# A change to a kernel

A Trainium2 kernel in raw Bass. Each change is traced through the code before it is run; then its result is given, and at the end why.

## The inputs

From the reference program:

~~~python
kernel_name = 'mk_vit_tower_postln_d1_tok_img256_r4_991035'
~~~

The reference program's inputs, by name, type and shape:

~~~text
x: float32 [16, 3, 128, 128]
L0_tok_conv_w: float32 [64, 3, 16, 16]
L0_tok_conv_b: float32 [64]
L0_tok_ln_w: float32 [64]
L0_tok_ln_b: float32 [64]
L0_tok_qkv_w: float32 [192, 64]
L0_tok_qkv_b: float32 [192]
L0_tok_proj_w: float32 [64, 64]
L0_tok_proj_b: float32 [64]
L0_tok_ff_w1: float32 [256, 64]
L0_tok_ff_b1: float32 [256]
L0_tok_ff_w2: float32 [64, 256]
L0_tok_ff_b2: float32 [64]
L0_attn_Wq: float32 [64, 64]
L0_attn_bq: float32 [64]
L0_attn_Wk: float32 [64, 64]
L0_attn_bk: float32 [64]
L0_attn_Wv: float32 [64, 64]
L0_attn_bv: float32 [64]
L0_attn_beta: float32 [2]
L0_ffn_ln1_w: float32 [64]
L0_ffn_ln2_w: float32 [64]
L0_ffn_wq: float32 [64, 64]
L0_ffn_wk: float32 [32, 64]
L0_ffn_wv: float32 [32, 64]
L0_ffn_wo: float32 [64, 64]
L0_ffn_router_w: float32 [8, 64]
L0_ffn_w1: float32 [8, 170, 64]
L0_ffn_w2: float32 [8, 64, 170]
L0_ffn_w3: float32 [8, 170, 64]
~~~

## The kernel

This version passes the check below. Parts that the changes do not touch are left out, as marked.

~~~python
import math
from contextlib import ExitStack
import concourse.bass as bass
from concourse import mybir
ALU = mybir.AluOpType
ACT = mybir.ActivationFunctionType
AX = mybir.AxisListType.X
F32 = mybir.dt.float32
F32R = mybir.dt.float32r
BF16 = mybir.dt.bfloat16
P = 128
B, C, IMG, PATCH = 16, 3, 128, 16
GRID = IMG // PATCH
N = GRID * GRID
D = 64
HALF = 64
COLS = B * N * D // P
HC = COLS // 2
KCH = C * PATCH * PATCH // P
W8 = B // 2
HEADS, HD = 8, 8
SLOTS = HEADS // 2
FF = 256
FH, FHD, FKV = 4, 16, 2
NE, HID = 8, 170
REST = HID - P
PER_REST = P // REST
RESTS = -(-NE // PER_REST)
CH = RESTS + NE
UPBUF = 3
def experts_of(chunk):
    if chunk < RESTS:
        return range(chunk * PER_REST, min((chunk + 1) * PER_REST, NE))
    return range(chunk - RESTS, chunk - RESTS + 1)
DOWN_AT = [D * sum(len(experts_of(ch)) for ch in range(n)) for n in range(CH + 1)]
EPS = 1e-5
EPS_RMS = 1e-6
XW = 2 * COLS + D
PACK_A = dict(ident=P, conv_b=1, centring=P, pos=N, ln_w=1, ln_b=1, ln2=1)
PACK_B = dict(ff1=FF, ff1_b=2, ff2=2 * D, ff2_b=1, wq=P, wk=P, wv=P, proj=P, bq=2, bk=1, bv=1, bp=1,
              slot_mask=SLOTS, group_mask=2)
PACK_C = dict(aq=P, ak=P, av=P, abq=1, abk=1, abv=D, beta=2, cosines=2 * N,
              fq=P, fq_turned=P, fk=P, fk_turned=P, fv=2 * FKV * FHD, fo=P, router=NE, rope_cos=N, rope_sin=N,
              causal=2 * N, fhead_mask=FH // 2, rank=NE, ln1=1, pick=2 * NE)
PACK_D = dict(up=2 * CH * P)
PACK_E = dict(down=DOWN_AT[CH])
def width(pack):
    return sum(pack.values())
def columns(pack, name):
    at = 0
    for key, n in pack.items():
        if key == name:
            return slice(at, at + n)
        at += n
    raise KeyError(name)
def build(nc, x, pack_a, pack_b, pack_c, pack_d, pack_e, out):
    with ExitStack() as ctx:
        def sb(name, shape, dt=F32):
            return ctx.enter_context(nc.sbuf_tensor(name, shape, dt))
        made = {}
        def sem(name):
            if name not in made:
                made[name] = ctx.enter_context(nc.semaphore(name))
            return made[name]
        idle_bf = sb("idle_bf", [P, 512], BF16)
        PS = ctx.enter_context(nc.psum_tensor("PS", [P, 8, 512], F32))
        A = sb("pack_a_sb", [P, width(PACK_A)])
# ... lines 68 to 73 left out
        def a(name):
            return A[:, columns(PACK_A, name)]
        def b(name):
            return Bp[:, columns(PACK_B, name)]
        def c(name):
            return Cp[:, columns(PACK_C, name)]
# ... lines 80 to 101 left out
        h2 = sb("h2", [P, COLS])
# ... lines 103 to 107 left out
        r1 = sb("r1", [P, W8, HEADS])
        top = sb("top", [P, 2, HEADS])
        shifted = sb("shifted", [P, 2, COLS])
        probs = sb("probs", [P, 2, COLS])
# ... lines 112 to 118 left out
        on = s2[:, :].rearrange("q (w d) -> q w d", d=D)
# ... lines 120 to 159 left out
        CONSTS = (1.0, EPS, EPS_RMS, EPS_RMS * EPS)
        def const(value):
            n = CONSTS.index(value)
            return consts[:, n:n + 1]
        def tiles(t):
            return t[:, :].rearrange("q (t d) -> q t d", d=D)
        def half(t, g):
            return t[:, g * HC:(g + 1) * HC]
        def vo_part(h2, p, g):
            return vo[HALF * h2:HALF * h2 + HALF, p, 4 * g:4 * g + 4, :, h2, 0:HD]
        def vo3_part(h2, p, g):
            return vo3[HALF * h2:HALF * h2 + HALF, p, 4 * g:4 * g + 4, :, h2, 0:FHD]
        SCORE_BANKS = (6, 2)
        TURNED_BANKS = ((1, 6), (5, 2))
        UP_BANKS = (6, 3, 0)
        DOWN_BANKS = (5, 2, 3, 4, 0, 1, 5)
        LAST_BANKS = (2, 3)
        ROUTED_BANK = 7
        SPREAD_BANKS = (6, 7)
        FINAL_BANKS = (0, 1)
        ROUTE_FROM = 14
        CENTRED_BANKS = (6, 1)
# ... lines 182 to 199 left out
        def _(pe):
            mm, tp = nc.tensor.matmul, nc.tensor.transpose
            ident = a("ident")
            def stay_awake(n, bank, cols=512):
                for _ in range(n):
                    mm(PS[:, bank, 0:cols], idle_bf[:, 0:P], idle_bf[:, 0:cols], start=True, stop=True)
            def conv_products(k):
                pe.wait_ge(sem(f"x_loaded{k}"), 16)
                for g in range(2):
                    for s in range(2):
                        first = s * COLS + g * HC
                        m = mm(PS[HALF * s:HALF * s + HALF, 4 + g, 0:HC], x_sb[:, k, 2 * COLS:XW], x_sb[:, k, first:first + HC],
                               start=(k == 0), stop=(k == KCH - 1))
                    if k == KCH - 1:
                        m.then_inc(sem("conv_summed"), 1)
            def ffn_up(name, src, u_banks, g):
                pe.wait_ge(sem(name + "_in"), g + 1)
                for m in range(2):
                    for s in range(2):
                        r = slice(HALF * s, HALF * s + HALF)
                        t = mm(PS[:, u_banks[g] + s, m * HC:(m + 1) * HC], b("ff1")[r, m * P:(m + 1) * P],
                               src[r, g * HC:(g + 1) * HC], start=True, stop=True)
                t.then_inc(sem(name + "_up"), 1)
            def ffn_down(name):
                for g in range(2):
                    for m in range(2):
                        pe.wait_ge(sem(name + "_gelu"), 2 * g + m + 1)
                        for s in range(2):
                            r = slice(HALF * s, HALF * s + HALF)
                            t = mm(PS[r, 6 + g, 0:HC], b("ff2")[:, m * D:(m + 1) * D],
                                   hidden[:, m, s, g * HC:(g + 1) * HC], start=(m == 0), stop=(m == 1))
                    t.then_inc(sem(name + "_down"), 1)
            def values(src, w, wide, bank, g):
                for u in (2 * g, 2 * g + 1):
                    at = (u % 2) * 2 * wide
                    t = mm(PS[:, bank, at:at + 2 * wide], src[:, u * P:(u + 1) * P], w, start=True, stop=True)
                return t
            pe.wait_ge(sem("idle_made"), 1)
# ... lines 238 to 259 left out
            for g in range(2):
                ffn_up("ffn1", h0, (0, 2), g)
            ffn_down("ffn1")
            for g in range(2):
# ... lines 264 to 268 left out
            def scores1(w):
                if w % 4 == 0:
                    pe.wait_ge(sem("q1_act"), w // 4 + 1)
                    pe.wait_ge(sem("k1_act"), w // 4 + 1)
                    pe.wait_ge(sem("k1_dve"), 3 * (w // 4 + 1))
                if w >= 2:
                    pe.wait_ge(sem("att1_shifted"), w - 1)
                if w == 1:
                    pe.wait_ge(sem("q1_act"), 2)
                    pe.wait_ge(sem("kf_ready"), 2)
                for s in range(2):
                    r = slice(HALF * s, HALF * s + HALF)
                    t = mm(PS[:, SCORE_BANKS[w % 2] + s, 0:HC], q_groups[r, w].rearrange("q h n -> q (h n)"),
                           k_slots[r, w].rearrange("q h n -> q (h n)"), start=True, stop=True)
                t.then_inc(sem("att1_scores"), 1)
            def turn1(w):
                pe.wait_ge(sem("att1_shifted"), w + 1)
                if w >= 2:
                    pe.wait_ge(sem("att1_probs"), w - 1)
                for ch in range(4):
                    t = tp(PS[:, w % 2, ch * P:(ch + 1) * P], shifted[:, w % 2, ch * P:(ch + 1) * P], ident)
                t.then_inc(sem("att1_turned"), 1)
            def mix1(w):
                if w % 4 == 0:
                    pe.wait_ge(sem("v1_act"), w // 4 + 1)
                    pe.wait_ge(sem("v1_dve"), w // 4 + 1)
                pe.wait_ge(sem("att1_probs"), w + 1)
                wide = 2 * (HD + 1)
                for s in range(2):
                    r = slice(HALF * s, HALF * s + HALF)
                    for ch in range(4):
                        at = ((w % 4) * 4 + ch) * wide
                        col = (2 * s + ch % 2) * P + (ch // 2) * HALF
                        t = mm(PS[r, 4 + w // 4, at:at + wide], probs[:, w % 2, col:col + HALF],
                               vo[:, w % 2, (w // 2) * 2 + s, ch].rearrange("q e d -> q (e d)"), start=True, stop=True)
                t.then_inc(sem("att1_mixed"), 1)
            def mixed_to_features(name, bank, g):
                pe.wait_ge(sem(name + "_divided"), g + 1)
                for w in range(4 * g, 4 * g + 4):
                    for s in range(2):
                        r = slice(HALF * s, HALF * s + HALF)
                        t = mm(PS[r, bank, (w % 4) * N:(w % 4 + 1) * N], on[r, w, :], ident[r, r], start=True, stop=True)
                t.then_inc(sem(name + "_back"), 1)
            def project1(g):
                pe.wait_ge(sem("att1_ready"), g + 1)
                mm(PS[:, 2 + g, 0:HC], b("proj"), half(attended, g),
                   start=True, stop=True).then_inc(sem("proj_mm"), 1)
            pe.wait_ge(sem("vo_set"), 3)
            for w in range(W8):
                scores1(w)
                if w == 1:
                    stay_awake(2, 1)
                if w >= 1:
                    turn1(w - 1)
                if w >= 2:
                    mix1(w - 2)
            stay_awake(2, 6)
            turn1(W8 - 1)
            mix1(W8 - 2)
            mixed_to_features("att1", 0, 0)
            mix1(W8 - 1)
            project1(0)
            mixed_to_features("att1", 1, 1)
            stay_awake(1, 7)
            project1(1)
            ffn_up("ffn2", h2, (4, 0), 0)
            ffn_up("ffn2", h2, (4, 0), 1)
            ffn_down("ffn2")
            def turn2(g):
                pe.wait_ge(sem("att2_shifted"), g + 1)
                for u in (2 * g, 2 * g + 1):
                    t = tp(PS[:, 4 * g + 1, (u % 2) * P:(u % 2 + 1) * P], s2_shift[:, u * P:(u + 1) * P], ident)
                t.then_inc(sem("att2_turned"), 1)
            pe.wait_ge(sem("pack_c_loaded"), 16)
            for g in range(2):
                pe.wait_ge(sem("h3_ready"), g + 1)
                cols = slice(g * HC, (g + 1) * HC)
                mm(PS[:, 4 * g, 0:HC], c("aq"), h3[:, cols], start=True, stop=True).then_inc(sem("q2_mm"), 1)
                mm(PS[:, 4 * g + 1, 0:HC], c("ak"), h3[:, cols], start=True, stop=True).then_inc(sem("k2_mm"), 1)
            pe.wait_ge(sem("bias_made"), 2)
            for g in range(2):
                pe.wait_ge(sem("q2_act"), g + 1)
                mm(PS[:, 4 * g, 0:HC].rearrange("q (w n) -> q w n", n=N), ident, bias[:, :].unsqueeze(1).to_broadcast([P, 4, N]),
                   start=True, stop=True, skip_group_check=True)
                pe.wait_ge(sem("k2_dve"), g + 1)
                for w in range(4 * g, 4 * g + 4):
                    for s in range(2):
                        r = slice(HALF * s, HALF * s + HALF)
                        t = mm(PS[r, 4 * g, (w % 4) * N:(w % 4 + 1) * N], q2[r, w * N:(w + 1) * N],
                               k2[r, w * N:(w + 1) * N], start=False, stop=True, skip_group_check=True)
                t.then_inc(sem("att2_scores"), 1)
            turn2(0)
            pe.wait_ge(sem("v2_centred"), 2)
            for g in range(2):
                values(h3, c("av"), D, 4 * g + 2, g).then_inc(sem("v2_mm"), 1)
            turn2(1)
# ... lines 365 to 369 left out
            for g in range(2):
                pe.wait_ge(sem("v2_ready"), g + 1)
                pe.wait_ge(sem("att2_probs"), g + 1)
                for u in (2 * g, 2 * g + 1):
                    for s in range(2):
                        for p in range(2):
                            r = slice(HALF * p, HALF * p + HALF)
                            at = ((u % 2) * 2 + s) * (D + 1)
                            t = mm(PS[r, 4 * g + 2, at:at + D + 1], p2[r, u, s * HALF:(s + 1) * HALF],
                                   v2[r, 2 * u + s, :], start=True, stop=True)
                t.then_inc(sem("att2_mixed"), 1)
# ... lines 381 to 394 left out
            def scores3(g, hg):
# ... lines 396 to 402 left out
                for w in range(4 * g, 4 * g + 4):
                    for s in range(2):
                        rows = slice(HALF * s + 32 * hg, HALF * s + 32 * hg + 32)
                        t = mm(PS[HALF * s:HALF * s + HALF, 4 * g + hg, (w % 4) * P:(w % 4 + 1) * P],
                               q3[rows, w * N:(w + 1) * N], k3_heads[rows, w].rearrange("q h n -> q (h n)"),
                               start=False, stop=True, skip_group_check=True)
                t.then_inc(sem("att3_scores"), 1)
            def turn3(i):
                if i >= 2:
                    pe.wait_ge(sem("att3_probs"), i - 1)
                pe.wait_ge(sem("att3_shifted"), i + 1)
                for n in range(4):
                    t = tp(PS[:, 2 + 4 * (i % 2), n * P:(n + 1) * P], shifted[:, i % 2, n * P:(n + 1) * P], ident)
                t.then_inc(sem("att3_turned"), 1)
            def mix3(i):
# ... lines 418 to 420 left out
                pe.wait_ge(sem("att3_probs"), i + 1)
                wide = 2 * (FHD + 1)
                for w in range(4 * g, 4 * g + 4):
                    for s in range(2):
                        r = slice(HALF * s, HALF * s + HALF)
                        at = ((w % 4) * FKV + ch) * wide
                        t = mm(PS[r, 3 + 4 * g, at:at + wide],
                               probs[:, i % 2, (w % 4) * P + s * HALF:(w % 4) * P + (s + 1) * HALF],
                               vo3[:, w % 2, (w // 2) * 2 + s, ch].rearrange("q e d -> q (e d)"), start=True, stop=True)
                t.then_inc(sem("att3_mixed"), 1)
            def open3(g):
                mm(PS[:, 4 * g, 0:HC], ident, half(h4, g), start=True, stop=True, skip_group_check=True)
# ... lines 433 to 435 left out
            for g in range(2):
                values(h4f, c("fv"), FKV * FHD, 3 + 4 * g, g).then_inc(sem("v3_mm"), 1)
            turn3(0)
            scores3(1, 0)
# ... lines 440 to 448 left out
            mix3(3)
            mixed_to_features("att3", 2, 0)
            stay_awake(1, 3)
            mixed_to_features("att3", 6, 1)
# ... lines 453 to 467 left out
            def router_products():
                pe.wait_ge(sem("router_made"), 3)
                for t8 in range(8):
                    u, s = t8 // 2, t8 % 2
                    t = mm(PS[:, 2, t8 * 2 * NE:(t8 + 1) * 2 * NE], xf[:, s, u * P:(u + 1) * P],
                           router_parts[:, :, :].rearrange("q l e -> q (l e)"), start=True, stop=True)
                t.then_inc(sem("logits_mm"), 1)
            pe.wait_ge(sem("xf_ready0"), 2)
            pe.wait_ge(sem("up_split"), 1)
            for n in range(2 * CH):
# ... lines 478 to 484 left out
                for v in range(2):
# ... lines 486 to 488 left out
                    t.then_inc(sem("up_mm"), 1)
            def expert_down(e, bank, tok):
                pe.wait_ge(sem("hh_ready"), 2 * (RESTS + e + 1))
                for ch, at in ((RESTS + e, DOWN_AT[RESTS + e]), (e // PER_REST, DOWN_AT[e // PER_REST] + e % PER_REST * D)):
                    for s in range(2):
                        r = slice(HALF * s, HALF * s + HALF)
                        t = mm(PS[r, bank, tok], down_w[:, at:at + D], hh[:, ch, s, tok],
                               start=(ch == RESTS + e), stop=(ch < RESTS))
                t.then_inc(sem("down_mm"), 1)
            def routes_to_rows():
                pe.wait_ge(sem("route_split"), 1)
                for u in range(4):
                    t = mm(PS[0:4 * NE, ROUTED_BANK, u * P:(u + 1) * P], route_parts[:, u].rearrange("q l k -> q (l k)"), ident,
                           start=True, stop=True)
                t.then_inc(sem("routes_turned"), 1)
            def spread_routes(e):
                pe.wait_ge(sem("route_rows_made"), 1)
                if e >= 2:
                    pe.wait_ge(sem("routes_out"), e - 1)
                mm(PS[:, SPREAD_BANKS[e % 2], :], pick[:, e, :], route_rows[:, :], start=True, stop=True)\
                    .then_inc(sem("routes_spread"), 1)
# ... lines 510 to 541 left out
        def _(act):
            f = nc.scalar.activation
            def bring_table(func):
                f(table_use[:, :], const(1.0), func)
            def roots(name, dst, factor, eps):
                for g in range(2):
                    act.wait_ge(sem(name + "_sq_sum"), g + 1)
                    f(dst[:, 4 * g:4 * g + 4], sq_sums[:, 4 * g:4 * g + 4], ACT.Sqrt, scale=factor, bias=const(eps))\
                        .then_inc(sem(name + "_std"), 1)
            def squares_of(name, ready, count, src):
                for g in range(2):
                    act.wait_ge(sem(ready), count[g])
                    f(half(squares, g), half(src, g), ACT.Square).then_inc(sem(name + "_squared"), 1)
            def gelus(name, u_banks):
                for g in range(2):
                    act.wait_ge(sem(name + "_up"), g + 1)
                    for m in range(2):
                        f(hidden[:, m, :, g * HC:(g + 1) * HC],
                          PS[:, u_banks[g]:u_banks[g] + 2, m * HC:(m + 1) * HC],
                          ACT.Gelu_apprx_tanh, bias=b("ff1_b")[:, m:m + 1]).then_inc(sem(name + "_gelu"), 1)
# ... lines 562 to 576 left out
            def queries1(g):
                act.wait_ge(sem("q1_mm"), g + 1)
                for h in range(2):
                    t = f(q_groups[:, 4 * g:4 * g + 4, h, :], PS[:, 2 * g, 0:HC].rearrange("q (w n) -> q w n", n=N), ACT.Identity,
                          scale=b("group_mask")[:, h:h + 1], bias=b("bq")[:, h:h + 1])
                t.then_inc(sem("q1_act"), 1)
            def last_slot1(g):
                act.wait_ge(sem("kf_ready"), g + 1)
                f(k_slots[:, 4 * g:4 * g + 4, SLOTS - 1, :], half(kf, g).rearrange("q (w n) -> q w n", n=N), ACT.Copy,
                  scale=b("slot_mask")[:, SLOTS - 1:SLOTS]).then_inc(sem("k1_act"), 1)
            def values1(g):
                act.wait_ge(sem("v1_mm"), g + 1)
                src = PS[HALF:P, 4 + g, 0:HC].rearrange("q (t c e d) -> q t c e d", t=4, c=4, e=2)
                for h2_ in range(2):
                    t = f(vo_part(h2_, 1, g), src[:, :, :, h2_, :], ACT.Copy)
                t.then_inc(sem("v1_act"), 1)
            queries1(0)
            last_slot1(0)
            queries1(1)
            bring_table(ACT.Exp)
            act.wait_ge(sem("vo_set"), 3)
            values1(0)
            scale1 = float(HD) ** -0.5
            between = [last_slot1, values1]
            for w in range(W8):
                act.wait_ge(sem("att1_turned"), w + 1)
                if w >= 2:
                    act.wait_ge(sem("att1_mixed"), w - 1)
                f(probs[:, w % 2, :], PS[:, w % 2, :], ACT.Exp, scale=scale1).then_inc(sem("att1_probs"), 1)
                if w < len(between):
                    between[w](1)
            for g in range(2):
                act.wait_ge(sem("att1_back"), g + 1)
                f(half(attended, g), PS[:, g, 0:HC], ACT.Copy).then_inc(sem("att1_ready"), 1)
            gelus("ffn2", (4, 0))
            act.wait_ge(sem("bias_made"), 2)
            for g in range(2):
                act.wait_ge(sem("q2_mm"), g + 1)
                f(half(q2, g), PS[:, 4 * g, 0:HC], ACT.Identity, scale=float(D) ** -0.5, bias=q2_bias[:, :])\
                    .then_inc(sem("q2_act"), 1)
            for g in range(2):
                act.wait_ge(sem("att2_turned"), g + 1)
                f(p2[:, 2 * g:2 * g + 2, :], PS[:, 4 * g + 1, 0:HC].rearrange("q (u n) -> q u n", n=P),
                  ACT.Exp).then_inc(sem("att2_probs"), 1)
            bring_table(ACT.Sqrt)
            squares_of("ln1", "ln1_in", (1, 2), sum2)
            for g in range(2):
                at = slice(4 * g, 4 * g + 4)
                act.wait_ge(sem("ln1_sq_sum"), g + 1)
                f(std_rms[:, at], sq_sums[:, at], ACT.Sqrt, scale=(1.0 + EPS_RMS) / D, bias=const(EPS_RMS * EPS))\
                    .then_inc(sem("rms1_std"), 1)
            roots("ln1", std, 1.0 / D, EPS)
            for g in range(2):
                act.wait_ge(sem("h4_turned"), g + 1)
                f(half(h4f, g), PS[:, 4 * g, 0:HC], ACT.Copy, scale=c("ln1")).then_inc(sem("h4f_ready"), 1)
            bring_table(ACT.Exp)
            for g in range(2):
                act.wait_ge(sem("kr_ready"), g + 1)
                for h in range(2):
                    t = f(k3_heads[:, 4 * g:4 * g + 4, h, :], half(kr, g).rearrange("q (w n) -> q w n", n=N),
                          ACT.Copy, scale=c("fhead_mask")[:, h:h + 1])
                t.then_inc(sem("k3_ready"), 1)
            act.wait_ge(sem("vo_set"), 6)
            for g in range(2):
                act.wait_ge(sem("v3_mm"), g + 1)
                for h2_ in range(2):
                    for p in range(2):
                        src = PS[HALF * p:HALF * (p + 1), 3 + 4 * g, 0:P].rearrange(
                            "q (t c d) -> q t c d", t=4, c=FKV)
                        t = f(vo3_part(h2_, p, g), src, ACT.Copy)
                t.then_inc(sem("v3_ready"), 1)
            scale3 = float(FHD) ** -0.5
            for i in range(4):
                act.wait_ge(sem("att3_turned"), i + 1)
                if i >= 2:
                    act.wait_ge(sem("att3_mixed"), i - 1)
                f(probs[:, i % 2, :], PS[:, 2 + 4 * (i % 2), :], ACT.Exp, scale=scale3).then_inc(sem("att3_probs"), 1)
            bring_table(ACT.Sqrt)
            for g in range(2):
# ... lines 656 to 687 left out
        def _(pool):
# ... lines 689 to 695 left out
            g_.memset(vo[:, :, :, :, :, :], 0.0).then_inc(sem("vo_set"), 1)
            for h2_ in range(2):
                pool.wait_ge(sem("vo_set"), h2_ + 1)
                g_.memset(vo[HALF * h2_:HALF * h2_ + HALF, :, :, :, h2_, HD:HD + 1], 1.0).then_inc(sem("vo_set"), 1)
            pool.wait_ge(sem("vo_set"), 3)
            g_.memset(vo3[:, :, :, :, :, :], 0.0).then_inc(sem("vo_set"), 1)
            for h2_ in range(2):
                pool.wait_ge(sem("vo_set"), h2_ + 4)
                g_.memset(vo3[HALF * h2_:HALF * h2_ + HALF, :, :, :, h2_, FHD:FHD + 1], 1.0).then_inc(sem("vo_set"), 1)
            pool.wait_ge(sem("vo_set"), 6)
            pool.wait_ge(sem("pack_a_loaded"), 16)
            pool.wait_ge(sem("pack_c_loaded"), 16)
            g_.tensor_scalar(router_s[:, :], c("router"), a("ln2"), None, ALU.mult).then_inc(sem("router_made"), 1)
            pool.wait_ge(sem("router_made"), 1)
            g_.tensor_copy(router_parts[:, 0], router_s[:, :]).then_inc(sem("router_made"), 1)
# ... lines 711 to 713 left out
            g_.tensor_copy(causal_bf[:, :].rearrange("q (t n) -> q t n", t=4),
                           c("causal").unsqueeze(1).to_broadcast([P, 4, 2 * N])).then_inc(sem("masks_made"), 1)
            g_.tensor_copy(ident_bf[:, :], a("ident")).then_inc(sem("masks_made"), 1)
            for g in range(2):
                pool.wait_ge(sem("rope_q"), g + 1)
                g_.tensor_tensor(half(q3, g), half(rope[:, 2], g), half(rope[:, 3], g), ALU.add).then_inc(sem("q3_ready"), 1)
            g_.tensor_copy(pick[:, :, :].rearrange("k e (s d) -> k e s d", d=D),
                           c("pick")[0:4 * NE].rearrange("k (e s) -> k e s", s=2).unsqueeze(3).to_broadcast([4 * NE, NE, 2, D]))\
                .then_inc(sem("masks_made"), 1)
            pool.wait_ge(sem("consts_made"), 2)
# ... lines 724 to 726 left out
        def _(ve):
            v = nc.vector
            def block_sums(name, w, n):
                v.reduce_sum(means[:, 0:n], w.rearrange("q (n d) -> q n d", d=D), AX).then_inc(sem(name + "_sum"), 1)
            def less_means(name, w, n):
                blocks = w.rearrange("q (n d) -> q n d", d=D)
                ve.wait_ge(sem(name + "_sum"), 1)
                return v.scalar_tensor_tensor(out=blocks, in0=means[:, 0:n].unsqueeze(2).to_broadcast([P, n, D]),
                                              scalar=-1.0 / D, in1=blocks, op0=ALU.mult, op1=ALU.add)
            def centre(name, w, n):
                block_sums(name, w, n)
                return less_means(name, w, n)
            def sum_squares(name, g):
                ve.wait_ge(sem(name + "_squared"), g + 1)
                v.reduce_sum(sq_sums[:, 4 * g:4 * g + 4], tiles(squares)[:, 4 * g:4 * g + 4], AX)\
                    .then_inc(sem(name + "_sq_sum"), 1)
            def invert(name, g, dst, src):
                ts = slice(4 * g, 4 * g + 4)
                ve.wait_ge(sem(name + "_std"), g + 1)
                v.reciprocal(dst[:, ts], src[:, ts]).then_inc(sem(name + "_rstd"), 1)
            def scale(name, g, dst, src, by):
                ts = slice(4 * g, 4 * g + 4)
                ve.wait_ge(sem(name + "_rstd"), g + 1)
                return v.tensor_tensor(tiles(dst)[:, ts], tiles(src)[:, ts], by[:, ts].unsqueeze(2).to_broadcast([P, 4, D]),
                                       ALU.mult)
            ve.wait_ge(sem("pack_a_loaded"), 16)
            ve.wait_ge(sem("conv_summed"), 2)
            v.tensor_scalar(half(emb, 1), PS[:, 5, 0:HC], a("conv_b"), None, ALU.add).then_inc(sem("emb_ready1"), 1)
            v.tensor_scalar(pos_b[:, :], a("pos"), a("ln_b"), None, ALU.add).then_inc(sem("pos_b_made"), 1)
            for g in range(2):
                sum_squares("ln0", g)
            for g in range(2):
# ... lines 759 to 761 left out
                v.tensor_tensor(tiles(normed)[:, ts], PS[:, CENTRED_BANKS[g], 0:HC].rearrange("q (t d) -> q t d", d=D),
                                rstd[:, ts].unsqueeze(2).to_broadcast([P, 4, D]), ALU.mult).then_inc(sem("ln0_normed"), 1)
            ve.wait_ge(sem("pack_b_loaded"), 16)
            ve.wait_ge(sem("proj_bv"), 1)
            v.tensor_tensor(proj_bias[:, :], PS[:, 3, 0:1], b("bp"), ALU.add).then_inc(sem("proj_bias_made"), 1)
            ve.wait_ge(sem("pos_b_made"), 1)
            places = pos_b[:, :].unsqueeze(1).to_broadcast([P, W8 // 2, N])
            for g in range(2):
                ve.wait_ge(sem("emb_turned"), g + 1)
                v.scalar_tensor_tensor(out=half(h0, g).rearrange("q (w n) -> q w n", n=N),
                                       in0=PS[:, 4 + g, 0:HC].rearrange("q (w n) -> q w n", n=N), scalar=a("ln_w"), in1=places,
                                       op0=ALU.mult, op1=ALU.add).then_inc(sem("ffn1_in"), 1)
            ve.wait_ge(sem("up_w_loaded"), 16)
            v.tensor_scalar(up_hi[:, :], up_w[:, :], a("ln2"), None, ALU.mult).then_inc(sem("up_high"), 1)
            ve.wait_ge(sem("up_high"), 1)
            v.scalar_tensor_tensor(out=up_lo[:, :], in0=up_w[:, :], scalar=a("ln2"), in1=up_hi[:, :].bitcast(F32),
                                   op0=ALU.mult, op1=ALU.subtract).then_inc(sem("up_split"), 1)
            def centre_values2():
                centre("av", c("av"), 2).then_inc(sem("v2_centred"), 1)
                ve.wait_ge(sem("v2_centred"), 1)
                centre("abv", c("abv"), 1).then_inc(sem("v2_centred"), 1)
            def make_bias():
                v.tensor_scalar(q2_bias[:, :], c("abq"), float(D) ** -0.5, None, ALU.mult)
                v.tensor_scalar(bias[:, :], c("cosines")[:, N:2 * N], c("beta")[:, 1:2], None, ALU.mult)\
                    .then_inc(sem("bias_made"), 1)
                ve.wait_ge(sem("bias_made"), 1)
                v.scalar_tensor_tensor(out=bias[:, :], in0=c("cosines")[:, 0:N], scalar=c("beta")[:, 0:1], in1=bias[:, :],
                                       op0=ALU.mult, op1=ALU.add).then_inc(sem("bias_made"), 1)
            def keys1(g):
                ve.wait_ge(sem("k1_mm"), g + 1)
                v.tensor_scalar(half(kf, g), PS[:, 2 * g + 1, 0:HC], b("bk"), None, ALU.add).then_inc(sem("kf_ready"), 1)
            def first_slots1(g, slots):
                ve.wait_ge(sem("kf_ready"), g + 1)
                for h in slots:
                    t = v.tensor_scalar(k_slots[:, 4 * g:4 * g + 4, h, :], half(kf, g).rearrange("q (w n) -> q w n", n=N),
                                        b("slot_mask")[:, h:h + 1], None, ALU.mult)
                t.then_inc(sem("k1_dve"), len(slots))
            def values1(g):
                ve.wait_ge(sem("v1_mm"), g + 1)
                src = PS[0:HALF, 4 + g, 0:HC].rearrange("q (t c e d) -> q t c e d", t=4, c=4, e=2)
                for h2_ in range(2):
                    t = v.tensor_copy(vo_part(h2_, 0, g), src[:, :, :, h2_, :])
                t.then_inc(sem("v1_dve"), 1)
            keys1(0)
            first_slots1(0, range(3))
            keys1(1)
            def shift(name, rows, n):
                ve.wait_ge(sem(name + "_scores"), n + 1)
                if n >= 2:
                    ve.wait_ge(sem(name + "_turned"), n - 1)
                tops = top[:, n % 2, :].rearrange("q (b h) -> q b h", b=2)
                v.reduce_max(tops, rows, AX).then_inc(sem(name + "_top"), 1)
                ve.wait_ge(sem(name + "_top"), n + 1)
                v.tensor_tensor(shifted[:, n % 2, :].rearrange("q (b h n) -> q b h n", b=2, n=N), rows,
                                tops.unsqueeze(3).to_broadcast([P, 2, 4, N]), ALU.subtract)\
                    .then_inc(sem(name + "_shifted"), 1)
            def divide(name, bank, g, heads, size):
                ve.wait_ge(sem(name + "_mixed"), (4 if name == "att1" else 2) * (g + 1))
                mix = PS[:, bank, 0:4 * heads * (size + 1)].rearrange("q (w h d) -> q w h d", w=4, h=heads)
                rec = r1[:, 4 * g:4 * g + 4, 0:heads]
                v.reciprocal(rec, mix[:, :, :, size]).then_inc(sem(name + "_recip"), 1)
                ve.wait_ge(sem(name + "_recip"), g + 1)
                v.tensor_tensor(on[:, 4 * g:4 * g + 4, :].rearrange("q w (h d) -> q w h d", h=heads), mix[:, :, :, 0:size],
                                rec.unsqueeze(3).to_broadcast([P, 4, heads, size]), ALU.mult)\
                    .then_inc(sem(name + "_divided"), 1)
            for w in range(W8):
                bank = SCORE_BANKS[w % 2]
                shift("att1", PS[:, bank:bank + 2, 0:HC].rearrange("q b (h n) -> q b h n", n=N), w)
                if w == 0:
                    ve.wait_ge(sem("vo_set"), 3)
                    values1(0)
                if w in (1, 2):
                    first_slots1(1, (range(2), range(2, 3))[w - 1])
                if w == 3:
                    values1(1)
                if w == 4:
                    ve.wait_ge(sem("pack_c_loaded"), 16)
                    centre_values2()
                if w == 5:
                    make_bias()
                if w == 6:
                    divide("att1", 4, 0, HEADS, HD)
            divide("att1", 5, 1, HEADS, HD)
            ve.wait_ge(sem("proj_bias_made"), 1)
            for g in range(2):
                ve.wait_ge(sem("proj_mm"), g + 1)
                v.scalar_tensor_tensor(out=half(h2, g), in0=PS[:, 2 + g, 0:HC], scalar=proj_bias[:, 0:1],
                                       in1=half(h0, g), op0=ALU.add, op1=ALU.add).then_inc(sem("ffn2_in"), 1)
            ve.wait_ge(sem("v2_centred"), 2)
            ve.wait_ge(sem("down_w_loaded"), 16)
            centre("down", down_w[:, :], DOWN_AT[CH] // D).then_inc(sem("down_centred"), 1)
            for g in range(2):
                ve.wait_ge(sem("ffn2_down"), g + 1)
                v.scalar_tensor_tensor(out=half(h3, g), in0=PS[:, 6 + g, 0:HC], scalar=b("ff2_b"),
                                       in1=half(h2, g), op0=ALU.add, op1=ALU.add).then_inc(sem("h3_ready"), 1)
            for g in range(2):
                ve.wait_ge(sem("k2_mm"), g + 1)
                v.tensor_scalar(half(k2, g), PS[:, 4 * g + 1, 0:HC], c("abk"), None, ALU.add).then_inc(sem("k2_dve"), 1)
            for g in range(2):
                ts = slice(4 * g, 4 * g + 4)
                rows = PS[:, 4 * g, 0:HC].rearrange("q (w n) -> q w n", n=N)
                ve.wait_ge(sem("att2_scores"), g + 1)
                v.reduce_max(s2_top[:, ts], rows, AX).then_inc(sem("att2_top"), 1)
                ve.wait_ge(sem("att2_top"), g + 1)
                v.tensor_tensor(tiles(s2_shift)[:, ts], rows, s2_top[:, ts].unsqueeze(2).to_broadcast([P, 4, N]),
                                ALU.subtract).then_inc(sem("att2_shifted"), 1)
            for g in range(2):
                ve.wait_ge(sem("v2_mm"), g + 1)
                v.tensor_tensor(v2[:, 4 * g:4 * g + 4, 0:D], PS[:, 4 * g + 2, 0:HC].rearrange("q (t d) -> q t d", d=D),
                                c("abv").unsqueeze(1).to_broadcast([P, 4, D]), ALU.add).then_inc(sem("v2_ready"), 1)
            for g in range(2):
                mixed2 = PS[:, 4 * g + 2, 0:4 * (D + 1)].rearrange("q (t d) -> q t d", d=D + 1)
                ve.wait_ge(sem("att2_mixed"), g + 1)
                v.reciprocal(r2[:, 4 * g:4 * g + 4], mixed2[:, :, D]).then_inc(sem("att2_recip"), 1)
            for g in range(2):
                ts = slice(4 * g, 4 * g + 4)
                mixed2 = PS[:, 4 * g + 2, 0:4 * (D + 1)].rearrange("q (t d) -> q t d", d=D + 1)
                ve.wait_ge(sem("att2_recip"), g + 1)
                v.tensor_tensor(tiles(o2)[:, ts], mixed2[:, :, 0:D], r2[:, ts].unsqueeze(2).to_broadcast([P, 4, D]),
                                ALU.mult).then_inc(sem("o2_ready"), 1)
            for g in range(2):
                ve.wait_ge(sem("h3_turned"), g + 1)
                ve.wait_ge(sem("o2_ready"), g + 1)
                v.tensor_tensor(half(sum2, g), PS[:, 4 * g + 3, 0:HC], half(o2, g), ALU.add).then_inc(sem("ln1_in"), 1)
            for g in range(2):
                sum_squares("ln1", g)
            for g in range(2):
                invert("rms1", g, rstd_rms, std_rms)
                scale("rms1", g, h4n, sum2, rstd_rms).then_inc(sem("h4n_ready"), 1)
            for g in range(2):
                invert("ln1", g, rstd, std)
            for g in range(2):
                scale("ln1", g, h4, sum2, rstd)
            cos = c("rope_cos").unsqueeze(1).to_broadcast([P, 4, N])
            sin = c("rope_sin").unsqueeze(1).to_broadcast([P, 4, N])
            for g in range(2):
                cols = slice(g * HC, (g + 1) * HC)
                for n in range(4):
                    ve.wait_ge(sem("qk3_mm"), 2 * g + n // 2 + 1)
                    t = v.tensor_tensor(rope[:, n, cols].rearrange("q (w n) -> q w n", n=N),
                                        PS[:, 1 + 4 * g + n // 2, (n % 2) * HC:(n % 2 + 1) * HC].rearrange(
                                            "q (w n) -> q w n", n=N),
                                        sin if n % 2 else cos, ALU.mult)
                    if n == 1:
                        t.then_inc(sem("rope_k"), 1)
                        ve.wait_ge(sem("rope_k"), g + 1)
                        v.tensor_tensor(half(kr, g), rope[:, 0, cols], rope[:, 1, cols], ALU.add).then_inc(sem("kr_ready"), 1)
                t.then_inc(sem("rope_q"), 1)
            for i in range(4):
                g, hg = i // 2, i % 2
                shift("att3", PS[:, 4 * g + hg, :].rearrange("q (b h n) -> q b h n", b=2, n=N), i)
            divide("att3", 3, 0, FH, FHD)
            divide("att3", 7, 1, FH, FHD)
            for g in range(2):
                sum_squares("rms2", g)
            def normalised(g):
                invert("rms2", g, rstd, std)
                ts = slice(4 * g, 4 * g + 4)
                ve.wait_ge(sem("rms2_rstd"), g + 1)
                v.tensor_tensor(tiles(h5n)[:, ts], PS[:, 4 * g, 0:HC].rearrange("q (t d) -> q t d", d=D),
                                rstd[:, ts].unsqueeze(2).to_broadcast([P, 4, D]), ALU.mult).then_inc(sem("rms2_normed"), 1)
            def low_part(g):
                ts = slice(4 * g, 4 * g + 4)
                ve.wait_ge(sem("high_ready"), g + 1)
                v.tensor_tensor(parts[:, ts, 1, :], tiles(h5n)[:, ts], parts[:, ts, 0, :], ALU.subtract)\
                    .then_inc(sem("parts_ready"), 1)
            normalised(0)
            normalised(1)
            low_part(0)
            low_part(1)
            for g in range(2):
                ve.wait_ge(sem("parts_turned"), g + 1)
                v.tensor_copy(half(xf[:, 0], g), PS[:, TURNED_BANKS[0][g], 0:HC]).then_inc(sem("xf_ready0"), 1)
            for g in range(2):
                v.tensor_tensor(half(h45, g), PS[:, 4 * g, 0:HC], half(h4, g), ALU.add).then_inc(sem("h45_ready"), 1)
            def spread(name):
                return few[name][:, :].unsqueeze(2).to_broadcast([P, 8, NE])
            rank = c("rank").unsqueeze(1).to_broadcast([P, 8, NE])
            logit_parts = PS[:, 2, 0:16 * NE].rearrange("q (t l e) -> q t l e", l=2, e=NE)
            logits = small["logits"][:, :, :]
            routed = sem("router_step")
            def top_of(dst, src):
                return lambda: v.reduce_max(few[dst][:, :], small[src][:, :, :], AX)
            def pair(dst, x0, x1, op):
                return lambda: v.tensor_tensor(small[dst][:, :, :], small[x0][:, :, :], x1, op)
            def few_pair(dst, x0, x1, op):
                return lambda: v.tensor_tensor(few[dst][:, :], few[x0][:, :], few[x1][:, :], op)
            router_steps = [
                lambda: v.reduce_sum(few["sum"][:, :], small["exp"][:, :, :], AX),
                lambda: v.reciprocal(few["rsum"][:, :], few["sum"][:, :]),
                pair("prob", "exp", spread("rsum"), ALU.mult),
                top_of("first", "prob"),
                pair("same1", "prob", spread("first"), ALU.is_equal),
                pair("rank1", "same1", rank, ALU.mult),
                top_of("first_rank", "rank1"),
                pair("one1", "rank1", spread("first_rank"), ALU.is_equal),
                lambda: v.scalar_tensor_tensor(out=small["prob2"][:, :, :], in0=small["one1"][:, :, :], scalar=-2.0,
                                               in1=small["prob"][:, :, :], op0=ALU.mult, op1=ALU.add),
                top_of("second", "prob2"),
                pair("same2", "prob2", spread("second"), ALU.is_equal),
                pair("rank2", "same2", rank, ALU.mult),
                top_of("second_rank", "rank2"),
                pair("one2", "rank2", spread("second_rank"), ALU.is_equal),
                pair("part1", "one1", spread("first"), ALU.mult),
                pair("part2", "one2", spread("second"), ALU.mult),
                pair("both", "part1", small["part2"][:, :, :], ALU.add),
                few_pair("total", "first", "second", ALU.add),
                lambda: v.tensor_scalar(few["total_eps"][:, :], few["total"][:, :], 1e-9, None, ALU.add),
                lambda: v.reciprocal(few["rtotal"][:, :], few["total_eps"][:, :]),
                pair("weights", "both", spread("rtotal"), ALU.mult),
            ]
            def route(first, last):
                for n in range(first, last):
                    if n == 0:
                        ve.wait_ge(sem("router_exp"), 1)
                    else:
                        ve.wait_ge(routed, n + 1)
                    router_steps[n]().then_inc(routed, 1)
            for n in range(2 * CH):
                ch, s = n // 2, n % 2
                ve.wait_ge(sem("gated"), n + 1)
                ve.wait_ge(sem("up_mm"), 2 * n + 2)
                v.tensor_tensor(hh[:, ch, s, :], PS[:, UP_BANKS[n % UPBUF] + 1, :], gate[:, n % UPBUF, :], ALU.mult)\
                    .then_inc(sem("hh_ready"), 1)
                if n == 0:
# ... lines 987 to 1009 left out
            for e in range(NE - 1):
                ve.wait_ge(sem("down_mm"), e + 1)
                ve.wait_ge(sem("routes_out"), e + 1)
                v.tensor_tensor(product[:, e], PS[:, DOWN_BANKS[e], :], spread_w[:, e % 4], ALU.mult)\
                    .then_inc(sem("expert_weighted"), 1)
                if e:
                    ve.wait_ge(sem("expert_weighted"), e + 1)
                    if e > 1:
                        ve.wait_ge(sem("experts_summed"), e - 1)
                    v.tensor_tensor(summed[:, :], product[:, 0] if e == 1 else summed[:, :], product[:, e], ALU.add)\
                        .then_inc(sem("experts_summed"), 1)
            ve.wait_ge(sem("routes_out"), NE)
            for g in range(2):
                cols = slice(g * HC, (g + 1) * HC)
                ve.wait_ge(sem("down_mm"), NE + g)
                v.tensor_tensor(product[:, NE - 1, cols], PS[:, LAST_BANKS[g], cols], spread_w[:, (NE - 1) % 4, cols], ALU.mult)\
                    .then_inc(sem("expert_weighted"), 1)
                ve.wait_ge(sem("experts_summed"), NE - 2)
# ... lines 1028 to 1039 left out
def layouts(np, t):
    def w(name):
        return np.asarray(t[name])
    def both(m):
        return np.concatenate([m, m], axis=0)
    def diag(m):
        n = m.shape[1]
        z = np.zeros((P, 2 * n), np.float32)
        z[:D, :n] = m
        z[D:, n:] = m
        return z
    def col(vec):
        return both(vec.reshape(D, 1))
    def row(vec):
        return np.broadcast_to(vec.reshape(1, -1), (P, vec.size))
    def pack(names, parts):
        assert {k: v.shape[1] for k, v in parts.items()} == names, \
            {k: v.shape for k, v in parts.items() if v.shape[1] != names.get(k)}
        return np.ascontiguousarray(np.concatenate([parts[k] for k in names], axis=1))
# ... lines 1059 to 1091 left out
    pack_c = pack(PACK_C, dict(
# ... lines 1093 to 1098 left out
        rope_cos=both(np.tile(cos, (FH, 1))), rope_sin=both(np.tile(sign * sin, (FH, 1))),
        causal=both(np.tile(causal, (1, 2))),
# ... lines 1101 to 1115 left out
def kernel(**inputs):
# ... lines 1117 to 1121 left out
    for name, arr in layouts(np, inputs).items():
        arrays[name + "_dram"] = arr
        args.append(nc.dram_tensor(name + "_dram", arr.shape, mybir.dt.from_np(arr.dtype), kind="ExternalInput").ap())
    args.append(nc.dram_tensor("out_dram", (B, N, D), F32, kind="ExternalOutput").ap())
# ... lines 1126 to 1129 left out
~~~

## The check

Each version is built for the chip and then run in the instruction-level simulator with its race detector on. The run must end, and the outputs must be finite and agree with the reference within bounds. A version can fail by a data race, a semaphore race, a deadlock, NaN or inf, wrong values, a read of memory that it has not written, or a refusal by the build. The simulator fills memory that was never written with NaN and refuses most reads of bytes that still belong to an earlier tile.

## Change 1, to the kernel above

~~~diff
--- before.py
+++ after.py
@@ -302,9 +302,9 @@
                         t = mm(PS[r, 4 + w // 4, at:at + wide], probs[:, w % 2, col:col + HALF],
                                vo[:, w % 2, (w // 2) * 2 + s, ch].rearrange("q e d -> q (e d)"), start=True, stop=True)
                 t.then_inc(sem("att1_mixed"), 1)
-            def mixed_to_features(name, bank, g):
-                pe.wait_ge(sem(name + "_divided"), g + 1)
-                for w in range(4 * g, 4 * g + 4):
+            def mixed_to_features(name, bank, g, windows=range(4), part=None):
+                pe.wait_ge(sem(name + "_divided"), (g if part is None else part) + 1)
+                for w in range(4 * g + windows[0], 4 * g + windows[-1] + 1):
                     for s in range(2):
                         r = slice(HALF * s, HALF * s + HALF)
                         t = mm(PS[r, bank, (w % 4) * N:(w % 4 + 1) * N], on[r, w, :], ident[r, r], start=True, stop=True)
@@ -327,11 +327,12 @@
             mix1(W8 - 2)
             mixed_to_features("att1", 0, 0)
             mix1(W8 - 1)
+            mixed_to_features("att1", 1, 1, range(3), 1)
             project1(0)
-            mixed_to_features("att1", 1, 1)
+            mixed_to_features("att1", 1, 1, range(3, 4), 2)
             stay_awake(1, 7)
+            ffn_up("ffn2", h2, (4, 0), 0)
             project1(1)
-            ffn_up("ffn2", h2, (4, 0), 0)
             ffn_up("ffn2", h2, (4, 0), 1)
             ffn_down("ffn2")
             def turn2(g):
@@ -606,7 +607,7 @@
                 if w < len(between):
                     between[w](1)
             for g in range(2):
-                act.wait_ge(sem("att1_back"), g + 1)
+                act.wait_ge(sem("att1_back"), 2 * g + 1)
                 f(half(attended, g), PS[:, g, 0:HC], ACT.Copy).then_inc(sem("att1_ready"), 1)
             gelus("ffn2", (4, 0))
             act.wait_ge(sem("bias_made"), 2)
@@ -815,14 +816,14 @@
                 v.tensor_tensor(shifted[:, n % 2, :].rearrange("q (b h n) -> q b h n", b=2, n=N), rows,
                                 tops.unsqueeze(3).to_broadcast([P, 2, 4, N]), ALU.subtract)\
                     .then_inc(sem(name + "_shifted"), 1)
-            def divide(name, bank, g, heads, size):
-                ve.wait_ge(sem(name + "_mixed"), (4 if name == "att1" else 2) * (g + 1))
-                mix = PS[:, bank, 0:4 * heads * (size + 1)].rearrange("q (w h d) -> q w h d", w=4, h=heads)
-                rec = r1[:, 4 * g:4 * g + 4, 0:heads]
+            def divide(name, bank, mixed, part, first, count, heads, size):
+                ve.wait_ge(sem(name + "_mixed"), mixed)
+                mix = PS[:, bank, 0:4 * heads * (size + 1)].rearrange("q (w h d) -> q w h d", w=4, h=heads)[:, first % 4:first % 4 + count]
+                rec = r1[:, first:first + count, 0:heads]
                 v.reciprocal(rec, mix[:, :, :, size]).then_inc(sem(name + "_recip"), 1)
-                ve.wait_ge(sem(name + "_recip"), g + 1)
-                v.tensor_tensor(on[:, 4 * g:4 * g + 4, :].rearrange("q w (h d) -> q w h d", h=heads), mix[:, :, :, 0:size],
-                                rec.unsqueeze(3).to_broadcast([P, 4, heads, size]), ALU.mult)\
+                ve.wait_ge(sem(name + "_recip"), part + 1)
+                v.tensor_tensor(on[:, first:first + count, :].rearrange("q w (h d) -> q w h d", h=heads), mix[:, :, :, 0:size],
+                                rec.unsqueeze(3).to_broadcast([P, count, heads, size]), ALU.mult)\
                     .then_inc(sem(name + "_divided"), 1)
             for w in range(W8):
                 bank = SCORE_BANKS[w % 2]
@@ -840,8 +841,9 @@
                 if w == 5:
                     make_bias()
                 if w == 6:
-                    divide("att1", 4, 0, HEADS, HD)
-            divide("att1", 5, 1, HEADS, HD)
+                    divide("att1", 4, 4, 0, 0, 4, HEADS, HD)
+            divide("att1", 5, 7, 1, 4, 3, HEADS, HD)
+            divide("att1", 5, 8, 2, 7, 1, HEADS, HD)
             ve.wait_ge(sem("proj_bias_made"), 1)
             for g in range(2):
                 ve.wait_ge(sem("proj_mm"), g + 1)
@@ -910,8 +912,8 @@
             for i in range(4):
                 g, hg = i // 2, i % 2
                 shift("att3", PS[:, 4 * g + hg, :].rearrange("q (b h n) -> q b h n", b=2, n=N), i)
-            divide("att3", 3, 0, FH, FHD)
-            divide("att3", 7, 1, FH, FHD)
+            divide("att3", 3, 2, 0, 0, 4, FH, FHD)
+            divide("att3", 7, 4, 1, 4, 4, FH, FHD)
             for g in range(2):
                 sum_squares("rms2", g)
             def normalised(g):
~~~

### Trace

1. The diff, hunk by hunk.
   - `mixed_to_features` gains `windows` and `part`. It touches the wait on `_divided`, the window range, `on`, and banks 0, 1, 2 and 6.
   - The PE sequence: bank 1 is now filled in two calls, windows 4..6 (`part` 1) before `project1(0)` and window 7 (`part` 2) after it. `ffn_up("ffn2", h2, (4, 0), 0)` moves ahead of `project1(1)`; it writes banks 4 and 5.
   - ACT: the wait on `att1_back` becomes `2 * g + 1`.
   - DVE `divide` takes the mixed count, part, first window and window count. It touches PSUM, `r1`, `on`, `_recip` and `_divided`.
   - DVE calls for att1: bank 4 (4, 0, 0, 4), bank 5 (7, 1, 4, 3), bank 5 (8, 2, 7, 1).
   - DVE calls for att3: (3, 2, 0, 0, 4) and (7, 4, 1, 4, 4).

2. Constants. COLS = 16*64*64/128 = 512, HC = 256, W8 = 8. One att1 window takes 8*(8+1) = 72 columns of mix, so four windows take 288.

3. Window ranges. `range(4)` with g=1 gives 4..7. `range(3)` gives `range(4, 7)`, windows 4, 5, 6. `range(3, 4)` gives `range(7, 8)`, window 7. Output columns `(w % 4) * N` are 0, 64, 128, then 192, so all 256 columns of bank 1 are written once. Every matmul has `start=True, stop=True`, so no later matmul relies on bits that another one clears.

4. Semaphore `att1_back`. The increments are 1 after group 0, 2 after windows 4..6, and 3 after window 7. ACT waits for 1 at g=0 and 3 at g=1. The count for g=1 can be met only once window 7 is in, so `attended` half 1 is complete. For att3 `part` is None and the wait stays g+1, and there is one increment per call.

5. Semaphores `att1_recip` and `att1_divided`. Parts 0, 1, 2 raise each to 1, 2, 3. DVE waits `part + 1` on its own reciprocal, which orders the read of `r1` after its write. PE waits for 1, 2, 3. The att3 calls have mixed counts 2 and 4, parts 0 and 1, first 0 and 4, count 4: the same as the old formulas.

6. Shapes and data for part 1. `first % 4` = 0, count 3, so `mix` covers windows 0..2 of bank 5, columns 0..215. `rec` is `r1[:, 4:7, 0:8]`, and `on[:, 4:7, :]` is the output. The broadcast is [P, 3, 8, 8]. For part 2, `first % 4` = 3, window 3, columns 216..287, `on[:, 7:8]`. The values are the right ones: `mix1(6)` is the seventh increment and `mix1(7)` the eighth. One PSUM input per VectorE instruction is legal.

7. Bank 1 before its first new write. `turn1(7)` writes bank 1 and ACT reads it with `f(probs[:, w % 2, :], PS[:, w % 2, :], ACT.Exp` for w=7. Formerly the `_divided` wait implied eight mixes. Can windows 4..6 now be written to bank 1 while Exp still reads it? PE runs `mix1(W8 - 1)` first, and that waits for `att1_probs` to reach 8. So the Exp has completed before PE proceeds.

8. Bank 5 during part 1. The new call is `divide("att1", 5, 7, 1, 4, 3, HEADS, HD)`. Its entry is `ve.wait_ge(sem(name + "_mixed"), mixed)` with 7, met by the completion of `mix1(6)`. It then runs `v.reciprocal(rec, mix[:, :, :, size])` and the `tensor_tensor`, both reading PS bank 5 on all 128 partitions.
   On PE the order after `mix1(6)` is `mixed_to_features("att1", 0, 0)`, then `mix1(7)`. That mix writes `PS[r, 4 + w // 4, at:at + wide]`, with 4 + 7//4 = 5: bank 5 again, `at` from (3*4+0)*18 = 216 up to 270, both partition halves.
   Is there anything that makes `mix1(7)` wait for DVE's reads, or the reverse?
   - `mix1(7)`: `w % 4` is 3, so no `v1` wait. Its only wait is `att1_probs` at 8.
   - `att1_probs` 8 comes from Exp of w=7, which waits for `att1_turned` 8 and `att1_mixed` 6. `turn1(7)` waits for `att1_shifted` 8, from `shift(7)`, which DVE runs before this divide.
   - `mixed_to_features("att1", 0, 0)` waits for `att1_divided` 1, the bank 4 divide of w=6, also before.
   - Part 1's completion raises `att1_recip` to 2 and `att1_divided` to 2. PE first waits for 2 after `mix1(7)`.
   - DVE in part 1 does not wait for `att1_mixed` 8.
   So no edge exists in either direction. The former version waited for 8 here, and that kept DVE off bank 5 until the last mix had landed.

9. Does the separation of columns (reads 0..215, writes 216..287) save it? By bytes they do not overlap. But the Trainium skill's page "PSUM — Partial Sum Buffer" says that a TensorE write and a VectorE read on one bank and 32-partition quadrant at the same time raise a collision error, even at disjoint columns, with wrong data in the reader; the guard must be by bank and quadrant. Both accesses here cover all four quadrants of bank 5. The printed code keeps to that elsewhere: `LAST_BANKS` gives each half of the last expert its own bank, and `values1` splits ACT and DVE by partition halves.

10. How near are the two in time? `mix1(7)` needs Exp of 512 columns, which begins after `turn1(7)`; `mix1(6)` runs meanwhile if its probabilities are in. DVE's reciprocal starts at the end of `mix1(6)` and its second instruction follows a semaphore round trip. The windows are close; an accidental gap is possible, but it is not an order.

11. Moved `ffn_up` g=0. It waits for `ffn2_in` 1, from DVE after `proj_mm` 1, and `project1(0)` precedes it on PE. `project1(1)` is needed only for `ffn2_in` 2, so there is no cycle. It writes banks 4 and 5: PE has already waited for `att1_divided` 3, so all divides have finished reading them. `project1(1)` writes bank 3 while DVE may read bank 2, and ACT's copy reads bank 0 or 1. No clash.

12. `ffn_up` g=1 writes banks 0 and 1. It waits for `ffn2_in` 2, which follows `proj_mm` 2, itself after `att1_ready` 2, so ACT's copies are over. `stay_awake(1, 7)` writes bank 7, last read by `shift(6)`, which `turn1(6)` waited for.

13. Weighing. Values, counts and progress hold: no deadlock, no unwritten read, no illegal operand. The one fault is step 8: DVE's part 1 reads of bank 5 and PE's `mix1(7)` writes to bank 5 are unordered, a PSUM bank conflict. The missing order is certain on every schedule; the remaining doubt is whether the detector judges by bank or by bytes and actual overlap in time. The forecast is a report of a data race at bank 5.

Verdict before the run: it fails with a data race (chance of passing: 24 in 100).

### Result

The version failed with a data race.

~~~text
PsumBankConflict: PSUM bank conflict (core 0): PE WRITE(PS) and the earlier DVE READ(PS) both use PSUM bank 5, partitions 0-31, and nothing orders them: the earlier instruction is DVE instruction #51 and engine PE is only synchronized with DVE instructions through #50.
Prior Instruction I-1226 : DVE Reciprocal wait:S[att1_mixed]>=7 out=[dt.float32@r1_set+32:[[64, 128], [1, 24]]] in=[dt.float32@PS_set+2568:[[4096, 128], [9, 24]]]  update:S[att1_recip]++1
Current Instruction I-328 :  PE Matmult wait:S[att1_probs]>=8 out=[dt.float32@PS_set+2776:[[4096, 64], [1, 18]]] in=[dt.float32@vo_set+1008:[[1152, 128], [1, 18]], dt.float32@probs_set+512:[[1024, 128], [1, 64]]] start_tensor_calc=True stop_tensor_calc=True tile_size=(128, 64) tile_position=(0, 0) 
~~~

## Trying a fix

Step 8 found it: DVE #51 is part 1's reciprocal, released by att1_mixed 7; the PE Matmult is mix1(7), behind att1_probs 8 alone. Both use bank 5. A wait for att1_divided 2 before mix1(7) covers both DVE reads and keeps the split.

~~~diff
--- before.py
+++ after.py
@@ -327,4 +327,5 @@
             mix1(W8 - 2)
             mixed_to_features("att1", 0, 0)
+            pe.wait_ge(sem("att1_divided"), 2)
             mix1(W8 - 1)
             mixed_to_features("att1", 1, 1, range(3), 1)
~~~

Part 1 raises att1_divided to 2 after its reciprocal and multiply, so mix1(7) follows both reads; part 2 already waits for that mix. Part 1 needs only seven mixes, all issued earlier, so no cycle arises. The third increment stays behind att1_mixed 8. The remaining risk is a fault masked by the first, around the moved ffn_up or bank 1, but banks 1 to 5 there look ordered. Chance of passing: 91 in 100.

The patched version passed the check.

The run confirms that the wait on `att1_divided` 2 orders both DVE reads of bank 5 before `mix1(7)`; the patched version was not run on a chip. The patch cures the fault. It gives up the overlap of part 1's division with the last mix and keeps the split and the moved `ffn_up`. Another place to mend is the last mix's bank: bank 7 is free there, if `mix1(7)` writes it and part 2's `divide` reads it.

## Why change 1 failed

The deciding rule comes from the Trainium skill's PSUM page: accesses by different engines must be ordered per bank and 32-partition quadrant, even at disjoint columns. Before the change, the second division waited for all eight mixes, so its reads of bank 5 began only after the last one had landed.

By that page a chip would be harmed whenever the accesses overlap: error status 1004 and wrong data in the reader (not run).

The trace in hindsight. Step 8 decided it, and the message confirms the pair it named. One side remark, in step 11, is false but harmless: when `project1(1)` writes bank 3, DVE's read of bank 2 and ACT's copies from banks 0 and 1 are already complete, because PE has by then waited for `ffn2_in` 1 in the moved `ffn_up` and for `att1_ready` 2 in `project1(1)`. Its conclusion of no clash holds. Recounting gives 72 columns per window, reads in columns 0 to 215, writes from 216 to 287, `att1_back` at 1, 2, 3 and `att1_divided` at 1, 2, 3, as written.

The result settles the doubt in step 13: the detector judges by bank and missing order, not by overlapping bytes. The closures in steps 7, 11 and 12 on banks 0, 1, 4, 5 and 7 agree with the patched version's pass in the simulator. The trace named no second fault, and that run showed none.

To carry over. When a PSUM reader's wait is lowered so that it starts on part of a bank, check whether another engine still has writes to that bank and quadrant ahead of it. Disjoint columns do not replace an ordering wait, a separate bank or a separate quadrant.
